# A change to a kernel

A Trainium2 kernel in raw Bass. Each change is traced through the code before it is run; then its result is given, and at the end why.

## The inputs

The reference program's inputs, by name, type and shape:

~~~text
x: float32 [32, 32, 256]
cond_2048: float32 [32, 256]
L0_cond_W_ih: float32 [256, 768]
L0_cond_W_hh: float32 [256, 768]
L0_cond_b_ih: float32 [768]
L0_cond_b_hh: float32 [768]
L0_attn_Wq: float32 [2048, 256]
L0_attn_Wk: float32 [2048, 256]
L0_attn_Wv: float32 [2048, 256]
L0_attn_Wo: float32 [256, 2048]
L0_attn_bo: float32 [256]
L0_cond2_b: float32 [256]
L0_ffn_router_w: float32 [8, 256]
L0_ffn_w1: float32 [8, 256, 128]
L0_ffn_w2: float32 [8, 256, 128]
L0_ffn_w3: float32 [8, 128, 256]
~~~

## The kernel

This version passes the check below. Parts that the changes do not touch are left out, as marked.

~~~python
from contextlib import ExitStack
import concourse.bass as bass
from concourse import mybir
F32 = mybir.dt.float32
F16 = mybir.dt.float16
U32 = mybir.dt.uint32
ALU = mybir.AluOpType
ACT = mybir.ActivationFunctionType
AX = mybir.AxisListType
P = 128
BATCH, STEPS, DIM = 32, 32, 256
TOKENS = BATCH * STEPS
KC = DIM // P
HEADS, HEAD_DIM = 32, 64
HALF = HEAD_DIM // 2
PER_GROUP = P // HALF
GROUPS = HEADS // PER_GROUP
CB = 4
CW = DIM // CB
TILE_B = P // STEPS
TILES = TOKENS // P
BH = BATCH // 2
TH = TOKENS // 2
TILES_H = TILES // 2
# ... lines 25 to 31 stand in the diff
QTILES = QT // P
SPLIT = 256.0
QKV_COLS = KC * 3 * DIM
WO_COLS = HP * DIM
W1_COLS = EXPERTS * KC * FF
W3_COLS = EXPERTS * DIM
RW_COLS = KC * EXPERTS
W1_AT, W2_AT, W3_AT = 0, W1_COLS, 2 * W1_COLS
QKV_AT = W3_AT + W3_COLS
WO_AT = QKV_AT + QKV_COLS
RW_AT = WO_AT + WO_COLS
SPLIT_COLS = RW_AT + RW_COLS
A_LOOPS = STEPS // 2
SPLIT_STEP = SPLIT_COLS // A_LOOPS
assert SPLIT_STEP * A_LOOPS == SPLIT_COLS
ROT = 6
TAB_MASK = ROT * STEPS
# ... lines 49 to 55 stand in the diff
            return ctx.enter_context(nc.sbuf_tensor(name, shape, dt))
        def pb(name, shape):
            return ctx.enter_context(nc.psum_tensor(name, shape, F32))
        def sem(name):
            return ctx.enter_context(nc.semaphore(name))
        ps_s = pb("ps_s", [P, 2, 512])
        ps_qk = pb("ps_qk", [P, 4, 512])
        ps_o = pb("ps_o", [P, 2, 512])
        xT = sb("xT", [P, KC, STEPS + 2, BATCH])
# ... lines 65 to 72 stand in the diff
        x_now = sb("x_now", [P, 2, KC, BATCH])
        state = sb("state", [P, CW])
        stateT = sb("stateT", [P, 2, KC, BATCH])
        rz = sb("rz", [P, 2 * CW])
        cand = sb("cand", [P, 3, CW])
        blend = sb("blend", [P, 4, CW])
        arena = sb("arena", [P, SPLIT_COLS])
        w_hi = sb("w_hi", [P, SPLIT_COLS], F16)
        w_lo = sb("w_lo", [P, SPLIT_COLS], F16)
        split_by = sb("split_by", [P, 1])
        raw_qkv = sb("raw_qkv", [P, QKV_COLS])
# ... lines 84 to 90 stand in the diff
        soft = sb("soft", [P, 2, TILES_H * PER_GROUP, STEPS])
        prob = sb("prob", [P, 2, TILES_H * PER_GROUP, STEPS])
        stats = sb("stats", [P, 2, 3, TILES_H * PER_GROUP])
        p_bd = sb("p_bd", [P, 2, TILES_H * PER_GROUP, P])
        o_hi = sb("o_hi", [P, HP, TOKENS], F16)
        o_lo = sb("o_lo", [P, HP, TOKENS], F16)
        qk_cols = 2 * TOKENS
# ... lines 98 to 119 stand in the diff
        iota = tab[:, TAB_IOTA:TAB_IOTA + EXPERTS]
        def qkv_w(w, kind, k):
            a = QKV_AT + (k * 3 + kind) * DIM
            return w[:, a:a + DIM]
        def over(table, n):
            return table.rearrange("p (o t) -> p o t", o=1).broadcast_to([P, n, STEPS])
# ... lines 126 to 128 left out
        consts_loaded = sem("consts_loaded")
# ... lines 130 to 133 left out
        k_diag_zeroed = sem("k_diag_zeroed")
# ... lines 135 to 137 left out
        gates_ready = sem("gates_ready")
# ... lines 139 to 149 left out
        w_headed = sem("w_headed")
        w_split = sem("w_split")
        x2_updated = sem("x2_updated")
# ... lines 153 to 161 left out
        scored = sem("scored")
# ... lines 163 to 167 left out
        rsum_ready = sem("rsum_ready")
        prob_ready = sem("prob_ready")
        prob_turned = sem("prob_turned")
        attended = sem("attended")
# ... lines 172 to 179 stand in the diff
        residual_turned = sem("residual_turned")
        residual_ready = sem("residual_ready")
        top_found = sem("top_found")
        top_cast = sem("top_cast")
        margin_ready = sem("margin_ready")
        odds_ready = sem("odds_ready")
        shares_ready = sem("shares_ready")
        picks_ready = sem("picks_ready")
        gates_summed = sem("gates_summed")
        expanded = sem("expanded")
        silu_ready = sem("silu_ready")
        hidden_ready = sem("hidden_ready")
        hidden_headed = sem("hidden_headed")
        hidden_split = sem("hidden_split")
        contracted = sem("contracted")
        combined = sem("combined")
        stored = sem("stored")
        block = ctx.enter_context(nc.Block())
        @block.sync
        def _(sp):
            sp.dma_start(xT[:, :, 0:STEPS, :], x_t).then_inc(gru_loaded, 16)
            sp.dma_start(wih[:, :, :, :], w_ih).then_inc(gru_loaded, 16)
# ... lines 202 to 213 stand in the diff
                sp.dma_start(raw_qkv[:, :], w_qkv[bass.ds(j, 1)].rearrange("o p c -> p (o c)")).then_inc(qkv_loaded, 16)
# ... lines 215 to 223 stand in the diff
                pe.matmul(ps, a_lo, b_hi, start=first, stop=False)
                pe.matmul(ps, a_hi, b_lo, start=False, stop=False)
                return pe.matmul(ps, a_hi, b_hi, start=False, stop=last)
            def gru_step(t, u):
                for c in range(CB):
                    pe.matmul(ps_o[BATCH * c:BATCH * (c + 1), u, 0:4 * CW], ones16[:, :], bias16[:, c, :],
                              start=True, stop=False, skip_group_check=True)
                pe.wait_ge(x_ready, t + 1)
                for k in range(KC):
                    for c in range(CB):
                        mm = pe.matmul(ps_o[BATCH * c:BATCH * (c + 1), u, 0:3 * CW], x_now[:, u, k, :], wih[:, k, c, :],
                                       start=False, stop=False, skip_group_check=True)
                mm.then_inc(x_projected, 1)
                pe.wait_ge(state_ready, t + 1)
                for k in range(KC):
                    for c in range(CB):
                        mm = pe.matmul(ps_o[BATCH * c:BATCH * (c + 1), u, CW:4 * CW], stateT[:, 1 - u, k, :],
                                       whh[:, k, c, :], start=False, stop=(k == KC - 1), skip_group_check=True)
                mm.then_inc(gates_ready, 1)
# ... lines 243 to 247 left out
            def project_qk(j, half):
                for pair in range(2):
# ... lines 250 to 260 left out
                    mm.then_inc(qk_projected, 1)
            def project_v(j):
                for n in range(TILES // 2):
# ... lines 264 to 274 left out
                    mm.then_inc(v_projected, 1)
            def score(g, half):
# ... lines 277 to 285 left out
                mm.then_inc(scored, 1)
            def attend(g, par, half, banks_free):
# ... lines 288 to 290 left out
                for hp in range(HP):
# ... lines 292 to 300 left out
                    mm.then_inc(attended, 1)
            def project_o(g):
                for m in range(KC):
                    for half in range(2):
                        for hp in range(HP):
                            at = WO_AT + hp * DIM + m * P
                            mm = three(ps_qk[:, 2 * m + half, :], w_hi[:, at:at + P], w_lo[:, at:at + P],
                                       o_hi[:, hp, half * TH:(half + 1) * TH], o_lo[:, hp, half * TH:(half + 1) * TH],
                                       hp == 0, hp == HP - 1)
                        mm.then_inc(o_projected, 1)
            def group(g, par, first=False, last=False):
                score(g, 0)
                score(g, 1)
                if not first:
                    pe.wait_ge(o_split, g * 4)
                    pe.wait_ge(o_w_ready, g)
                    pe.wait_ge(qk_products, g * 4 + 4)
                    project_o(g - 1)
                if not last:
                    pe.wait_ge(qk_w_ready, g + 1)
                    pe.wait_ge(x2_updated, g * 4 + 4)
                    project_qk(g + 1, 0)
                    pe.wait_ge(v_w_ready, g + 1)
                    project_v(g + 1)
                    project_qk(g + 1, 1)
                attend(g, par, 0, g * 4 + (4 if last else 8))
                attend(g, par, 1, None)
            pe.wait_ge(w_split, A_LOOPS)
            pe.wait_ge(hs_saved, STEPS + 2)
# ... lines 330 to 332 left out
            group(0, 0, first=True)
            with pe.Fori(0, (GROUPS - 2) // 2) as i:
                for par in range(2):
                    group(i * 2 + (par + 1), 1 - par)
            group(GROUPS - 1, (GROUPS - 1) % 2, last=True)
            pe.wait_ge(o_split, 4 * GROUPS)
# ... lines 339 to 350 stand in the diff
                for q in range(QTILES):
                    mm = three(ps_o[:, e % 2, q * DIM:(q + 1) * DIM],
# ... lines 353 to 385 stand in the diff
            for row in (0, 32):
# ... lines 387 to 393 stand in the diff
                    act.wait_ge(gates_ready, t + 1)
                    nc.scalar.activation(rz[:, :], ps_o[:, u, CW:3 * CW], ACT.Tanh, scale=0.5).then_inc(rz_ready, 1)
                    act.wait_ge(cand_summed, t + 1)
                    nc.scalar.activation(cand[:, 2, :], cand[:, 1, :], ACT.Tanh).then_inc(cand_ready, 1)
            for m in range(KC):
                nc.scalar.activation(x2[:, m, :, :], xT[:, m, 0:STEPS, :].rearrange("p t b -> p b t"), ACT.Identity,
                                     bias=bo_s[:, m:m + 1]).then_inc(x2_updated, 2)
            def spread_k(j, half):
                act.wait_ge(qk_rotated, j * 4 + (2 * half + 2))
                for h in range(PER_GROUP):
                    rows = slice(HALF * h, HALF * (h + 1))
                    last = nc.scalar.copy(k_bd[rows, :, half * BH:(half + 1) * BH, h, :],
                                          k_s[rows, :, half * BH:(half + 1) * BH, :])
                last.then_inc(k_spread, 1)
            def exponent(g, half):
                act.wait_ge(shifted, g * 2 + (half + 1))
                nc.scalar.activation(prob[:, half, :, :], soft[:, half, :, :], ACT.Exp).then_inc(exp_ready, 1)
            def head_o(g, n):
                act.wait_ge(attended, g * 4 + (n + 1))
                half, hp = n // 2, n % 2
                nc.scalar.copy(o_hi[:, hp, half * TH:(half + 1) * TH], ps_o[:, hp, :]).then_inc(o_headed, 1)
            def take_v(j, par):
# ... lines 416 to 424 stand in the diff
                exponent(g, 1)
# ... lines 426 to 476 stand in the diff
            dve.wait_ge(bias_ready, 2)
            nc.vector.tensor_tensor(bias16[32:64, :, :], bias_raw[32:64, :, :], bias16[32:64, :, :], ALU.subtract)\
                .then_inc(bias_ready, 1)
            dve.wait_ge(gru_loaded, 64)
            nc.vector.transpose(stateT[:, 1, :, :].rearrange("p e b -> p (e b)"), state[:, :]).then_inc(state_ready, 1)
            with dve.Fori(0, A_LOOPS) as i:
                for u in range(2):
# ... lines 484 to 492 left out
                    nc.vector.tensor_scalar(blend[:, 1, :], z, 0.5, 0.5, ALU.mult, ALU.add).then_inc(z_ready, 1)
                    dve.wait_ge(z_ready, t + 1)
                    nc.vector.tensor_tensor(blend[:, 2, :], blend[:, 1, :], state[:, :], ALU.mult).then_inc(blend_ready, 1)
                    dve.wait_ge(cand_ready, t + 1)
                    nc.vector.tensor_tensor(blend[:, 3, :], cand[:, 2, :], blend[:, 0, :], ALU.mult).then_inc(blend_ready, 1)
                    dve.wait_ge(blend_ready, t * 2 + 2)
                    nc.vector.tensor_tensor(state[:, :], blend[:, 3, :], blend[:, 2, :], ALU.add).then_inc(state_new, 1)
# ... lines 500 to 502 left out
            def rotate(j, half, pair):
# ... lines 504 to 516 left out
                nc.vector.tensor_tensor(into[:, 1, 1], src[:, 0], over(sin, BH), ALU.mult).then_inc(qk_products, 1)
# ... lines 518 to 520 left out
            def softmax_front(g, half):
                dve.wait_ge(scored, g * 2 + (half + 1))
                nc.vector.tensor_tensor(soft[:, half, :, :], ps_s[:, half, :].rearrange("p (r t) -> p r t", t=STEPS),
                                        over(mask, rows), ALU.add).then_inc(masked, 1)
# ... lines 525 to 530 left out
            def softmax_back(g, half):
                dve.wait_ge(exp_ready, g * 2 + (half + 1))
                nc.vector.tensor_reduce(stats[:, half, 1, :], prob[:, half, :, :], AX.X, ALU.add).then_inc(sum_ready, 1)
# ... lines 534 to 539 left out
                for b in range(TILE_B):
                    part = slice(STEPS * b, STEPS * (b + 1))
                    last = nc.vector.transpose(p_bd[part, half, :, STEPS * b:STEPS * (b + 1)], soft[part, half, :, :])
                last.then_inc(prob_turned, 1)
            def tail_o(g, n):
                half, hp = n // 2, n % 2
                dve.wait_ge(o_headed, g * 4 + (n + 1))
                cols = slice(half * TH, (half + 1) * TH)
                nc.vector.tensor_tensor(o_lo[:, hp, cols], ps_o[:, hp, :], o_hi[:, hp, cols], ALU.subtract)\
                    .then_inc(o_split, 1)
            def add_o(g):
                dve.wait_ge(x2_updated, g * 4 + 4)
                for m in range(KC):
                    for half in range(2):
                        dve.wait_ge(o_projected, g * 4 + (2 * m + half + 1))
# ... lines 555 to 561 stand in the diff
            def group(g, first=False, last=False):
                softmax_front(g, 0)
                softmax_front(g, 1)
                if not first:
                    add_o(g - 1)
                softmax_back(g, 0)
                if not last:
                    rotate(g + 1, 0, 0)
                    rotate(g + 1, 0, 1)
                softmax_back(g, 1)
                if not last:
                    rotate(g + 1, 1, 0)
                    rotate(g + 1, 1, 1)
                for n in range(4):
                    tail_o(g, n)
            group(0, first=True)
# ... lines 578 to 656 stand in the diff
            nc.gpsimd.memset(xT[:, :, STEPS:STEPS + 2, :], 0.0).then_inc(o_w_ready, 1)
            nc.gpsimd.memset(p_bd[:, :, :, :], 0.0).then_inc(pool_set, 1)
            pool.wait_ge(pool_set, 1)
            pool.wait_ge(gru_loaded, 64)
            for u in range(2):
                nc.gpsimd.tensor_copy(x_now[:, u, :, :], xT[:, :, u, :]).then_inc(x_ready, 1)
            pool.wait_ge(first_loaded, 16)
            with pool.Fori(0, A_LOOPS) as i:
                cols = bass.ds(i * SPLIT_STEP, SPLIT_STEP)
                for u in range(2):
# ... lines 667 to 675 left out
                    if u == 0:
                        nc.gpsimd.tensor_tensor(arena[:, cols], arena[:, cols],
                                                split_by[:, 0:1].broadcast_to([P, SPLIT_STEP]), ALU.mult).then_inc(w_scaled, 1)
                    pool.wait_ge(hs_hi_saved, t + 1)
                    nc.gpsimd.tensor_tensor(lo, stateT[:, u, :, :], hi, ALU.subtract).then_inc(hs_saved, 1)
                    if u == 0:
                        pool.wait_ge(w_scaled, i + 1)
                        nc.gpsimd.tensor_copy(w_hi[:, cols], arena[:, cols]).then_inc(w_headed, 1)
# ... lines 684 to 687 left out
            def add_products(j, half, pair):
# ... lines 689 to 692 left out
                nc.gpsimd.tensor_tensor(into, both[:, 0], both[:, 1], ALU.add).then_inc(qk_rotated, 1)
# ... lines 694 to 696 left out
            def split_cols(raw, head, tail, order, ready):
# ... lines 698 to 700 left out
                nc.gpsimd.tensor_tensor(head, raw, by, ALU.mult).then_inc(w_headed, 1)
                pool.wait_ge(w_headed, order)
                nc.gpsimd.tensor_tensor(raw, raw, by, ALU.mult).then_inc(w_scaled, 1)
                pool.wait_ge(w_scaled, order)
                nc.gpsimd.tensor_tensor(tail, raw, head, ALU.subtract).then_inc(ready, 1)
# ... lines 706 to 714 left out
            def split_o(j, order):
                pool.wait_ge(o_loaded, j * 16)
                pool.wait_ge(o_projected, j * 4)
                split_cols(raw_o[:, :], w_hi[:, WO_AT:WO_AT + WO_COLS], w_lo[:, WO_AT:WO_AT + WO_COLS], order, o_w_ready)
            def products(j, half):
                for pair in range(2):
                    add_products(j, half, pair)
            def group(g, order, first=False, last=False):
# ... lines 723 to 728 stand in the diff
                if not last:
                    split_qk(g + 2, order + (1 if first else 2))
            products(0, 0)
            split_v(1, A_LOOPS + 1)
            products(0, 1)
            split_qk(1, A_LOOPS + 2)
            group(0, A_LOOPS + 3, first=True)
            with pool.Fori(1, GROUPS - 2) as g:
# ... lines 737 to 753 stand in the diff
    cos, sin = np.cos(angle).astype(np.float32), np.sin(angle).astype(np.float32)
    t = np.zeros((P, TAB_COLS), np.float32)
    for pair, scale in enumerate((HEAD_DIM ** -0.5 / SPLIT, 1.0 / SPLIT)):
        for n, table in enumerate((cos, sin, -sin)):
            at = (3 * pair + n) * STEPS
            t[:, at:at + STEPS] = np.tile(table * np.float32(scale), (P // HALF, 1))
# ... lines 760 to 764 left out
def kernel(**inputs):
# ... lines 766 to 769 left out
    con = np.ascontiguousarray
    x_t = con(a["x"].transpose(2, 1, 0).reshape(KC, P, STEPS, BATCH).transpose(1, 0, 2, 3))
    h0 = con(a["cond_2048"].reshape(BATCH, CB, CW).transpose(1, 0, 2).reshape(P, CW))
    w_ih = con(a["L0_cond_W_ih"].reshape(KC, P, 3, CB, CW).transpose(1, 0, 3, 2, 4)[:, :, :, [2, 0, 1]]
# ... lines 774 to 776 left out
    w_hh = con(state_rows(a["L0_cond_W_hh"]).reshape(P, KC, 3, CB, CW).transpose(0, 1, 3, 2, 4)
               .reshape(P, KC, CB, 3 * CW))
    bi, bh = (a[n].reshape(3, CB, CW) for n in ("L0_cond_b_ih", "L0_cond_b_hh"))
    gate_bias = np.zeros((2, CB, 4 * CW), np.float32)
# ... lines 781 to 786 left out
    qkv = np.stack([rotary_rows(a["L0_attn_Wq"]), rotary_rows(a["L0_attn_Wk"]),
                    a["L0_attn_Wv"].reshape(GROUPS, VW, DIM)], 1)
    qkv = qkv.transpose(0, 3, 1, 2)
    qkv = con(np.stack([state_rows(w) for w in qkv]).reshape(GROUPS, P, QKV_COLS))
    w_o = con(a["L0_attn_Wo"].T.reshape(GROUPS, HP, P, DIM).transpose(0, 2, 1, 3).reshape(GROUPS, P, WO_COLS))
    def up(w):
        return w.reshape(EXPERTS, KC, P, FF).transpose(2, 0, 1, 3).reshape(P, W1_COLS)
# ... lines 794 to 804 stand in the diff
    args = [nc.dram_tensor(f"{n}_dram", v.shape, mybir.dt.from_np(v.dtype), kind="ExternalInput").ap()
            for n, v in arrays.items()]
    out = nc.dram_tensor("out_dram", (QUARTERS, QTILES, P, DIM), F32, kind="ExternalOutput").ap()
    block_kernel(nc, *args, out)
    r = _run(nc, [{f"{n}_dram": v for n, v in arrays.items()}], core_ids=[0])
    return r.results[0]["out_dram"].reshape(BATCH, STEPS, DIM)
~~~

## The check

Each version is built for the chip and then run in the instruction-level simulator with its race detector on. The run must end, and the outputs must be finite and agree with the reference within bounds. A version can fail by a data race, a semaphore race, a deadlock, NaN or inf, wrong values, a read of memory that it has not written, or a refusal by the build. The simulator fills memory that was never written with NaN and refuses most reads of bytes that still belong to an earlier tile.

## Change 1, to the kernel above

~~~diff
--- before.py
+++ after.py
@@ -25,7 +25,7 @@
 HP = PER_GROUP // 2
 VW = PER_GROUP * HEAD_DIM
 EXPERTS, FF = 8, 128
-TAPS = STEPS
+CH_GROUPS = DIM // CB
 QUARTERS = 4
 QB = BATCH // QUARTERS
 QT = TOKENS // QUARTERS
@@ -49,7 +49,7 @@
 TAB_IDENT = TAB_MASK + STEPS
 TAB_IOTA = TAB_IDENT + P
 TAB_COLS = TAB_IOTA + EXPERTS
-def block_kernel(nc: bass.Bass, x_t, h0, w_ih, w_hh, gate_bias, w_first, w_qkv, w_o, bo, tables, taps, conv_b, out):
+def block_kernel(nc: bass.Bass, x_t, h0, w_ih, w_hh, gate_bias, w_first, w_qkv, w_o, bo, tables, w_conv, conv_b, out):
     ctx = ExitStack()
     with ctx:
         def sb(name, shape, dt=F32):
@@ -65,8 +65,8 @@
         x2 = sb("x2", [P, KC, BATCH, STEPS])
         hs_hi = sb("hs_hi", [P, KC, BATCH, STEPS], F16)
         hs_lo = sb("hs_lo", [P, KC, BATCH, STEPS], F16)
-        wih = sb("wih", [P, KC, CB, 3 * CW])
-        whh = sb("whh", [P, KC, CB, 3 * CW])
+        w_gru = sb("w_gru", [P, 2, KC, CB, 3 * CW])
+        wih, whh = w_gru[:, 0], w_gru[:, 1]
         bias_raw = sb("bias_raw", [P, CB, 4 * CW])
         bias16 = sb("bias16", [P, CB, 4 * CW], F16)
         ones16 = sb("ones16", [P, BATCH], F16)
@@ -84,7 +84,6 @@
         raw_o = sb("raw_o", [P, WO_COLS])
         tab = sb("tab", [P, TAB_COLS])
         bo_s = sb("bo_s", [P, KC])
-        taps_s = sb("taps_s", [P, KC, TAPS])
         conv_bs = sb("conv_bs", [P, KC])
         k_bd = sb("k_bd", [P, 2, BATCH, PER_GROUP, STEPS])
         v_s = sb("v_s", [P, 2, TILES, VW])
@@ -98,22 +97,29 @@
         q_s = arena[:, 0:qk_cols].rearrange("p (a b t) -> p a b t", a=2, b=BATCH)
         k_s = arena[:, qk_cols:2 * qk_cols].rearrange("p (a b t) -> p a b t", a=2, b=BATCH)
         prods = arena[:, 2 * qk_cols:4 * qk_cols].rearrange("p (u n c) -> p u n c", u=2, n=2)
-        c_f = k_bd[:, :, :, :, :].rearrange("p a b h t -> p (a b h t)")
-        x2_q = c_f[:, 0:KC * QT].rearrange("p (m c) -> p m c", m=KC)
-        y_f = c_f[:, 512:512 + KC * QT].rearrange("p (m b t) -> p m b t", m=KC, b=QB)
-        gate_f = c_f[:, 1024:1536].rearrange("p (u c) -> p u c", u=2)
-        hid_f = c_f[:, 1536:2048].rearrange("p (u c) -> p u c", u=2)
-        out_f = c_f[:, 2048:2560].rearrange("p (q c) -> p q c", q=QTILES)
-        y_hi = sb("y_hi", [P, KC, QT], F16)
-        y_lo = sb("y_lo", [P, KC, QT], F16)
+        conv_raw = w_gru[:, :, :, :, :].rearrange("p a k c g -> p (a k c g)")[:, 0:CH_GROUPS * STEPS]\
+            .rearrange("p (g t) -> p g t", g=CH_GROUPS)
+        conv_w = xT[:, :, :, :].rearrange("p k t b -> p (k t b)")[:, 0:CH_GROUPS * STEPS].bitcast(F16)\
+            .rearrange("p (g t n) -> p g t n", g=CH_GROUPS, n=2)
+        conv_bd = k_bd[:, :, :, :, :].rearrange("p a b h t -> p (a b h t)").bitcast(F16)\
+            .rearrange("p (g c t n) -> p g c t n", g=CH_GROUPS, c=CB, n=2)
+        x_turned_f = arena[:, 0:qk_cols].rearrange("p (m b c) -> p m b c", m=KC, b=BATCH)
+        y_turned_f = arena[:, qk_cols:2 * qk_cols].rearrange("p (m b t) -> p m b t", m=KC, b=BATCH)
+        out_f = arena[:, 2 * qk_cols:3 * qk_cols].rearrange("p (n c) -> p n c", n=TILES)
+        at = 3 * qk_cols
+        gate_f = arena[:, at:at + 2 * QT].rearrange("p (u c) -> p u c", u=2)
+        hid_f = arena[:, at + 2 * QT:at + 4 * QT].rearrange("p (u c) -> p u c", u=2)
+        xc_hi = hs_hi[:, :, :, :].rearrange("p m a b -> p m (a b)")
+        xc_lo = hs_lo[:, :, :, :].rearrange("p m a b -> p m (a b)")
+        y_hi, y_lo = o_hi, o_lo
         hid_hi = sb("hid_hi", [P, 2, QT], F16)
         hid_lo = sb("hid_lo", [P, 2, QT], F16)
-        logits = sb("logits", [P, QTILES, EXPERTS])
-        top = sb("top", [P, QTILES, 8])
-        top_at = sb("top_at", [P, QTILES, 8], U32)
-        top_f = sb("top_f", [P, QTILES, 8])
-        route = sb("route", [P, QTILES, 4])
-        pick = sb("pick", [P, QTILES, 3, EXPERTS])
+        logits = sb("logits", [P, TILES, EXPERTS])
+        top = sb("top", [P, TILES, 8])
+        top_at = sb("top_at", [P, TILES, 8], U32)
+        top_f = sb("top_f", [P, TILES, 8])
+        route = sb("route", [P, TILES, 4])
+        pick = sb("pick", [P, TILES, 3, EXPERTS])
         rot = [tab[:, n * STEPS:(n + 1) * STEPS] for n in range(ROT)]
         mask = tab[:, TAB_MASK:TAB_MASK + STEPS]
         ident = tab[:, TAB_IDENT:TAB_IDENT + P]
@@ -172,8 +178,16 @@
         o_headed = sem("o_headed")
         o_split = sem("o_split")
         o_projected = sem("o_projected")
-        quarter_copied = sem("quarter_copied")
-        conv_step = [sem(f"conv_step{m}") for m in range(KC)]
+        conv_loaded = sem("conv_loaded")
+        conv_w_headed = sem("conv_w_headed")
+        conv_w_split = sem("conv_w_split")
+        conv_bd_act = sem("conv_bd_act")
+        conv_bd_pool = sem("conv_bd_pool")
+        x_turned = sem("x_turned")
+        x_headed = sem("x_headed")
+        x_split = sem("x_split")
+        convolved = sem("convolved")
+        y_turned = sem("y_turned")
         y_headed = sem("y_headed")
         y_split = sem("y_split")
         routed = sem("routed")
@@ -202,12 +216,13 @@
             sp.dma_start(state[:, :], h0).then_inc(gru_loaded, 16)
             sp.dma_start(whh[:, :, :, :], w_hh).then_inc(gru_loaded, 16)
             sp.dma_start(tab[:, :], tables).then_inc(consts_loaded, 16)
-            sp.dma_start(taps_s[:, :, :], taps).then_inc(consts_loaded, 16)
             sp.dma_start(conv_bs[:, :], conv_b).then_inc(consts_loaded, 16)
             sp.dma_start(bo_s[:, :], bo).then_inc(consts_loaded, 16)
             sp.dma_start(arena[:, :], w_first).then_inc(first_loaded, 16)
             sp.dma_start(raw_qkv[:, :], w_qkv[0]).then_inc(qkv_loaded, 16)
             sp.dma_start(raw_o[:, :], w_o[0]).then_inc(o_loaded, 16)
+            sp.wait_ge(gates_ready, STEPS)
+            sp.dma_start(conv_raw, w_conv).then_inc(conv_loaded, 16)
             with sp.Fori(1, GROUPS - 1) as j:
                 sp.wait_ge(v_w_ready, j)
                 sp.wait_ge(qk_w_ready, j)
@@ -215,9 +230,10 @@
                 sp.wait_ge(o_w_ready, j + 1)
                 sp.dma_start(raw_o[:, :], w_o[bass.ds(j, 1)].rearrange("o p c -> p (o c)")).then_inc(o_loaded, 16)
             with sp.Fori(0, QUARTERS) as n:
-                sp.wait_ge(combined, n * (QTILES * EXPERTS) + QTILES * EXPERTS)
-                sp.dma_start(out[bass.ds(n, 1)].rearrange("o q p c -> p (o q) c"), out_f).then_inc(stored, 16)
-            sp.wait_ge(stored, 16 * (QUARTERS + 1))
+                sp.wait_ge(combined, n * EXPERTS + EXPERTS)
+                sp.dma_start(out[bass.ds(n, 1)].rearrange("o q p c -> p (o q) c"), out_f[:, bass.ds(n * QTILES, QTILES), :])\
+                    .then_inc(stored, 16)
+            sp.wait_ge(stored, 16 * QUARTERS)
         @block.tensor
         def _(pe):
             def three(ps, a_hi, a_lo, b_hi, b_lo, first, last):
@@ -339,12 +355,30 @@
             pe.wait_ge(x2_updated, 4 * GROUPS)
             pe.wait_ge(o_w_ready, GROUPS)
             project_o(GROUPS - 1)
-            def expand(e):
-                for n, at in enumerate((W1_AT, W2_AT)):
+            def turn_residual(tiles):
+                for tile in tiles:
+                    bank = (ps_s, ps_o)[tile // TILES_H]
+                    at = tile % TILES_H * DIM
+                    for m in range(KC):
+                        a, b = divmod(at + m * P, 512)
+                        mm = pe.matmul(bank[:, a, b:b + P], x2[:, m, tile * TILE_B:(tile + 1) * TILE_B, :], ident,
+                                       start=True, stop=True)
+                mm.then_inc(residual_turned, 1)
+            def convolve(m):
+                pe.wait_ge(x_split, m + 1)
+                for d in range(STEPS):
+                    w = conv_bd[:, m * STEPS + d].rearrange("p c t n -> p (c t) n")
+                    cols = slice(d * BATCH, (d + 1) * BATCH)
+                    a, b = divmod(d * BATCH, 512)
+                    mm = three(ps_qk[:, 2 * m + a, b:b + BATCH], w[:, :, 0], w[:, :, 1],
+                               xc_hi[:, m, cols], xc_lo[:, m, cols], True, True)
+                mm.then_inc(convolved, 1)
+            def expand(n, e):
+                for i, at in enumerate((W1_AT, W2_AT)):
                     for k in range(KC):
                         a = at + (e * KC + k) * FF
-                        mm = three(ps_s[:, e % 2, n * QT:(n + 1) * QT], w_hi[:, a:a + FF], w_lo[:, a:a + FF],
-                                   y_hi[:, k, :], y_lo[:, k, :], k == 0, k == KC - 1)
+                        mm = three(ps_s[:, e % 2, i * QT:(i + 1) * QT], w_hi[:, a:a + FF], w_lo[:, a:a + FF],
+                                   y_hi[:, k, bass.ds(n * QT, QT)], y_lo[:, k, bass.ds(n * QT, QT)], k == 0, k == KC - 1)
                 mm.then_inc(expanded, 1)
             def contract(e):
                 a = W3_AT + e * DIM
@@ -353,33 +387,41 @@
                                hid_hi[:, e % 2, q * P:(q + 1) * P], hid_lo[:, e % 2, q * P:(q + 1) * P],
                                w_hi[:, a:a + DIM], w_lo[:, a:a + DIM], True, True)
                 mm.then_inc(contracted, 1)
-            pe.wait_ge(consts_loaded, 64)
+            pe.wait_ge(consts_loaded, 48)
             pe.wait_ge(x2_updated, 4 * GROUPS + 4)
-            with pe.Fori(0, QUARTERS) as n:
-                pe.wait_ge(quarter_copied, n + 1)
-                for q in range(QTILES):
-                    for m in range(KC):
-                        mm = pe.matmul(ps_qk[:, 1, q * DIM + m * P:q * DIM + (m + 1) * P],
-                                       x2_q[:, m, q * P:(q + 1) * P], ident, start=True, stop=True)
-                mm.then_inc(residual_turned, 1)
-                pe.wait_ge(y_split, n + 1)
-                for q in range(QTILES):
-                    for k in range(KC):
-                        a = RW_AT + k * EXPERTS
-                        mm = three(ps_qk[:, 0, q * EXPERTS:(q + 1) * EXPERTS],
-                                   y_hi[:, k, q * P:(q + 1) * P], y_lo[:, k, q * P:(q + 1) * P],
-                                   w_hi[:, a:a + EXPERTS], w_lo[:, a:a + EXPERTS], k == 0, k == KC - 1)
-                mm.then_inc(routed, 1)
-                for e in range(EXPERTS + 2):
-                    if e < EXPERTS:
-                        if e >= 2:
-                            pe.wait_ge(hidden_ready, n * EXPERTS + (e - 1))
-                        expand(e)
-                    if e >= 2:
+            turn_residual(range(TILES_H))
+            pe.wait_ge(conv_bd_act, 1)
+            pe.wait_ge(conv_bd_pool, 2)
+            convolve(0)
+            turn_residual(range(TILES_H, TILES))
+            convolve(1)
+            pe.wait_ge(y_split, KC)
+            for tile in range(TILES):
+                for k in range(KC):
+                    a = RW_AT + k * EXPERTS
+                    mm = three(ps_qk[:, 0, tile * EXPERTS:(tile + 1) * EXPERTS],
+                               y_hi[:, k, tile * P:(tile + 1) * P], y_lo[:, k, tile * P:(tile + 1) * P],
+                               w_hi[:, a:a + EXPERTS], w_lo[:, a:a + EXPERTS], k == 0, k == KC - 1)
+            mm.then_inc(routed, 1)
+            pe.wait_ge(residual_ready, 2)
+            def experts(n, first=False):
+                for e in range(EXPERTS):
+                    if not (first and e < 2):
+                        pe.wait_ge(hidden_ready, n * EXPERTS + (e - 1))
+                    expand(n, e)
+                    if not (first and e < 2):
                         pe.wait_ge(hidden_split, n * EXPERTS + (e - 1))
-                        if e >= 4:
-                            pe.wait_ge(combined, n * (QTILES * EXPERTS) + QTILES * (e - 3))
-                        contract(e - 2)
+                        if not (first and e < 4):
+                            pe.wait_ge(combined, n * EXPERTS + (e - 3))
+                        contract((e - 2) % EXPERTS)
+            experts(0, first=True)
+            with pe.Fori(1, QUARTERS) as n:
+                experts(n)
+            for e in range(EXPERTS - 2, EXPERTS):
+                at = (QUARTERS - 1) * EXPERTS + e
+                pe.wait_ge(hidden_split, at + 1)
+                pe.wait_ge(combined, at - 1)
+                contract(e)
         @block.scalar
         def _(act):
             act.wait_ge(bias_zeroed, 1)
@@ -387,7 +429,7 @@
                 act.dma_start(bias_raw[row:row + 2, :, :], gate_bias).then_inc(bias_loaded, 16)
             nc.scalar.preload_act_table(ACT.Exp)
             act.wait_ge(gru_loaded, 64)
-            act.wait_ge(consts_loaded, 64)
+            act.wait_ge(consts_loaded, 48)
             with act.Fori(0, A_LOOPS) as i:
                 for u in range(2):
                     t = i * 2 + u
@@ -416,9 +458,9 @@
                 for n in range(TILES // 2):
                     act.wait_ge(v_projected, j * 4 + (n + 1))
                     nc.scalar.copy(v_s[:, par, 2 * n:2 * n + 2, :], ps_o[:, n % 2, :]).then_inc(v_ready, 1)
-            act.wait_ge(k_diag_zeroed, 1)
+            act.wait_ge(k_diag_zeroed, 2)
+            take_v(0, 0)
             spread_k(0, 0)
-            take_v(0, 0)
             spread_k(0, 1)
             def group(g, par, last=False):
                 exponent(g, 0)
@@ -426,51 +468,62 @@
                 if not last:
                     take_v(g + 1, 1 - par)
                     spread_k(g + 1, 0)
-                head_o(g, 0)
+                for n in range(3):
+                    head_o(g, n)
                 if not last:
                     spread_k(g + 1, 1)
-                for n in range(1, 4):
-                    head_o(g, n)
+                head_o(g, 3)
             group(0, 0)
             with act.Fori(0, (GROUPS - 2) // 2) as i:
                 for par in range(2):
                     group(i * 2 + (par + 1), 1 - par)
-            group(GROUPS - 1, (GROUPS - 1) % 2, last=True)
+            exponent(GROUPS - 1, 0)
+            exponent(GROUPS - 1, 1)
+            act.wait_ge(conv_w_split, 1)
+            for c in range(2):
+                rows = slice(STEPS * c, STEPS * (c + 1))
+                last = nc.scalar.copy(conv_bd[rows, :, c], conv_w[rows, :, :, :])
+            last.then_inc(conv_bd_act, 1)
+            for n in range(4):
+                head_o(GROUPS - 1, n)
             nc.scalar.preload_act_table(ACT.Silu)
-            act.wait_ge(x2_updated, 4 * GROUPS + 4)
-            nc.scalar.copy(x2_q, x2[:, :, 0:QB, :].rearrange("p m b t -> p m (b t)")).then_inc(quarter_copied, 1)
-            def quarter(n, more):
-                for m in range(KC):
-                    act.wait_ge(conv_step[m], n * TAPS + TAPS)
-                nc.scalar.copy(y_hi[:, :, :], y_f.rearrange("p m b t -> p m (b t)")).then_inc(y_headed, 1)
-                act.wait_ge(residual_turned, n + 1)
-                act.wait_ge(stored, n * 16 + 16)
-                nc.scalar.copy(out_f, ps_qk[:, 1, :]).then_inc(residual_ready, 1)
-                if more:
-                    nc.scalar.copy(x2_q, x2[:, :, bass.ds(n * QB + QB, QB), :].rearrange("p m b t -> p m (b t)"))\
-                        .then_inc(quarter_copied, 1)
-                act.wait_ge(margin_ready, n + 1)
-                nc.scalar.activation(route[:, :, 1:2], route[:, :, 0:1], ACT.Tanh, scale=0.5 / SPLIT).then_inc(odds_ready, 1)
-                for e in range(EXPERTS + 1):
-                    if e < EXPERTS:
-                        act.wait_ge(expanded, n * EXPERTS + (e + 1))
-                        if e >= 2:
-                            act.wait_ge(hidden_ready, n * EXPERTS + (e - 1))
-                        nc.scalar.activation(gate_f[:, e % 2, :], ps_s[:, e % 2, 0:QT], ACT.Silu, scale=1.0 / SPLIT)\
-                            .then_inc(silu_ready, 1)
-                    if e >= 1:
-                        act.wait_ge(hidden_ready, n * EXPERTS + e)
-                        if e >= 3:
-                            act.wait_ge(contracted, n * EXPERTS + (e - 2))
-                        nc.scalar.copy(hid_hi[:, (e - 1) % 2, :], hid_f[:, (e - 1) % 2, :]).then_inc(hidden_headed, 1)
-            with act.Fori(0, QUARTERS - 1) as n:
-                quarter(n, True)
-            quarter(QUARTERS - 1, False)
+            for m in range(KC):
+                act.wait_ge(x_turned, m + 1)
+                nc.scalar.copy(xc_hi[:, m, :].rearrange("p (c b) -> p b c", b=BATCH), x_turned_f[:, m]).then_inc(x_headed, 1)
+            for half in range(2):
+                act.wait_ge(residual_turned, half + 1)
+                bank = (ps_s, ps_o)[half]
+                nc.scalar.copy(out_f[:, half * TILES_H:(half + 1) * TILES_H, :].rearrange("p n c -> p (n c)"),
+                               bank[:, :, :].rearrange("p a c -> p (a c)")).then_inc(residual_ready, 1)
+            for m in range(KC):
+                act.wait_ge(y_turned, m + 1)
+                nc.scalar.activation(y_hi[:, m, :], y_turned_f[:, m].rearrange("p b t -> p (b t)"), ACT.Identity,
+                                     bias=conv_bs[:, m:m + 1]).then_inc(y_headed, 1)
+            act.wait_ge(margin_ready, 1)
+            nc.scalar.activation(route[:, :, 1:2], route[:, :, 0:1], ACT.Tanh, scale=0.5 / SPLIT).then_inc(odds_ready, 1)
+            def silu(n, e, first):
+                act.wait_ge(expanded, n * EXPERTS + (e + 1))
+                if not (first and e < 2):
+                    act.wait_ge(hidden_ready, n * EXPERTS + (e - 1))
+                nc.scalar.activation(gate_f[:, e % 2, :], ps_s[:, e % 2, 0:QT], ACT.Silu, scale=1.0 / SPLIT)\
+                    .then_inc(silu_ready, 1)
+            def head_hidden(n, e, first):
+                act.wait_ge(hidden_ready, n * EXPERTS + (e + 1))
+                if not (first and e < 2):
+                    act.wait_ge(contracted, n * EXPERTS + (e - 1))
+                nc.scalar.copy(hid_hi[:, e % 2, :], hid_f[:, e % 2, :]).then_inc(hidden_headed, 1)
+            def quarter(n, first=False):
+                for e in range(EXPERTS):
+                    silu(n, e, first)
+                    head_hidden(n, e, first)
+            quarter(0, first=True)
+            with act.Fori(1, QUARTERS) as n:
+                quarter(n)
         @block.vector
         def _(dve):
             nc.vector.memset(bias_raw[:, :, :], 0.0).then_inc(bias_zeroed, 1)
             nc.vector.memset(ones16[:, :], 1.0).then_inc(bias_ready, 1)
-            nc.vector.memset(k_bd[:, 0, :, :, :], 0.0).then_inc(stored, 16)
+            nc.vector.memset(k_bd[:, 0, :, :, :], 0.0).then_inc(k_diag_zeroed, 1)
             nc.vector.memset(k_bd[:, 1, :, :, :], 0.0).then_inc(k_diag_zeroed, 1)
             dve.wait_ge(bias_loaded, 32)
             nc.vector.tensor_copy(bias16[:, :, :], bias_raw[:, :, :]).then_inc(bias_ready, 1)
@@ -555,7 +608,7 @@
                         part = x2[:, m, half * BH:(half + 1) * BH, :].rearrange("p b t -> p (b t)")
                         nc.vector.scalar_tensor_tensor(part, ps_qk[:, 2 * m + half, :], 1.0 / (SPLIT * SPLIT), part,
                                                        ALU.mult, ALU.add).then_inc(x2_updated, 1)
-            dve.wait_ge(consts_loaded, 64)
+            dve.wait_ge(consts_loaded, 48)
             for half in range(2):
                 for pair in range(2):
                     rotate(0, half, pair)
@@ -578,79 +631,93 @@
             with dve.Fori(1, GROUPS - 1) as g:
                 group(g)
             group(GROUPS - 1, last=True)
+            def turn_x(m):
+                dve.wait_ge(x2_updated, 4 * GROUPS + 2 * (m + 1))
+                nc.vector.transpose(x_turned_f[:, m].rearrange("p b c -> p (b c)"), x2[:, m, :, :].rearrange("p b t -> p (b t)"))\
+                    .then_inc(x_turned, 1)
+            def tail_x(m):
+                dve.wait_ge(x_headed, m + 1)
+                nc.vector.tensor_tensor(xc_lo[:, m, :].rearrange("p (c b) -> p b c", b=BATCH), x_turned_f[:, m],
+                                        xc_hi[:, m, :].rearrange("p (c b) -> p b c", b=BATCH), ALU.subtract)\
+                    .then_inc(x_split, 1)
+            def turn_y(m):
+                dve.wait_ge(convolved, m + 1)
+                nc.vector.transpose(y_turned_f[:, m], ps_qk[:, 2 * m:2 * m + 2, :].rearrange("p a (c b) -> p b (a c)", b=BATCH))\
+                    .then_inc(y_turned, 1)
+            def tail_y(m):
+                dve.wait_ge(y_headed, m + 1)
+                nc.vector.scalar_tensor_tensor(y_lo[:, m, :], y_turned_f[:, m].rearrange("p b t -> p (b t)"),
+                                               conv_bs[:, m:m + 1], y_hi[:, m, :], ALU.add, ALU.subtract).then_inc(y_split, 1)
             add_o(GROUPS - 1)
-            x2_qv = x2_q.rearrange("p m (b t) -> p m b t", b=QB)
-            def convolve(n, lags):
-                for lag in lags:
-                    for m in range(KC):
-                        w = taps_s[:, m, TAPS - 1 - lag:TAPS - lag]
-                        if lag == 0:
-                            nc.vector.tensor_scalar(y_f[:, m], x2_qv[:, m], w, conv_bs[:, m:m + 1], ALU.mult, ALU.add)\
-                                .then_inc(conv_step[m], 1)
-                            continue
-                        dve.wait_ge(conv_step[m], n * TAPS + lag)
-                        nc.vector.scalar_tensor_tensor(y_f[:, m, :, lag:], x2_qv[:, m, :, 0:STEPS - lag], w,
-                                                       y_f[:, m, :, lag:], ALU.mult, ALU.add).then_inc(conv_step[m], 1)
-            def choose(n):
-                dve.wait_ge(routed, n + 1)
-                nc.vector.tensor_copy(logits[:, :, :], ps_qk[:, 0, 0:QTILES * EXPERTS].rearrange("p (q e) -> p q e", q=QTILES))
-                dve.drain()
-                for q in range(QTILES):
-                    nc.vector.max(top[:, q, :], logits[:, q, :])
-                dve.drain()
-                for q in range(QTILES):
-                    nc.vector.max_index(top_at[:, q, :], top[:, q, :], logits[:, q, :]).then_inc(top_found, 1)
-                nc.vector.tensor_tensor(route[:, :, 0:1], top[:, :, 0:1], top[:, :, 1:2], ALU.subtract)\
-                    .then_inc(margin_ready, 1)
-                dve.wait_ge(top_found, n * QTILES + QTILES)
-                nc.vector.tensor_copy(top_f[:, :, :], top_at[:, :, :]).then_inc(top_cast, 1)
-                dve.wait_ge(odds_ready, n + 1)
-                nc.vector.tensor_scalar(route[:, :, 2:3], route[:, :, 1:2], 0.5 / SPLIT, 0.5 / SPLIT, ALU.mult, ALU.add)
-                nc.vector.tensor_scalar(route[:, :, 3:4], route[:, :, 1:2], -0.5 / SPLIT, 0.5 / SPLIT, ALU.mult, ALU.add)\
-                    .then_inc(shares_ready, 1)
-                dve.wait_ge(top_cast, n + 1)
-                dve.wait_ge(shares_ready, n + 1)
-                for q in range(QTILES):
-                    for s in range(2):
-                        last = nc.vector.tensor_scalar(pick[:, q, s, :], iota, top_f[:, q, s:s + 1], route[:, q, 2 + s:3 + s],
-                                                       ALU.is_equal, ALU.mult)
-                last.then_inc(picks_ready, 1)
-                dve.wait_ge(picks_ready, n + 1)
-                nc.vector.tensor_tensor(pick[:, :, 2, :], pick[:, :, 0, :], pick[:, :, 1, :], ALU.add).then_inc(gates_summed, 1)
-                dve.wait_ge(gates_summed, n + 1)
-            def hidden(n, e):
+            turn_x(0)
+            turn_x(1)
+            tail_x(0)
+            tail_x(1)
+            turn_y(0)
+            turn_y(1)
+            tail_y(0)
+            tail_y(1)
+            dve.wait_ge(routed, 1)
+            nc.vector.tensor_copy(logits[:, :, :], ps_qk[:, 0, 0:TILES * EXPERTS].rearrange("p (q e) -> p q e", q=TILES))
+            dve.drain()
+            for q in range(TILES):
+                nc.vector.max(top[:, q, :], logits[:, q, :])
+            dve.drain()
+            nc.vector.tensor_tensor(route[:, :, 0:1], top[:, :, 0:1], top[:, :, 1:2], ALU.subtract)\
+                .then_inc(margin_ready, 1)
+            for q in range(TILES):
+                nc.vector.max_index(top_at[:, q, :], top[:, q, :], logits[:, q, :]).then_inc(top_found, 1)
+            dve.wait_ge(top_found, TILES)
+            nc.vector.tensor_copy(top_f[:, :, :], top_at[:, :, :]).then_inc(top_cast, 1)
+            dve.wait_ge(odds_ready, 1)
+            nc.vector.tensor_scalar(route[:, :, 2:3], route[:, :, 1:2], 0.5 / SPLIT, 0.5 / SPLIT, ALU.mult, ALU.add)
+            nc.vector.tensor_scalar(route[:, :, 3:4], route[:, :, 1:2], -0.5 / SPLIT, 0.5 / SPLIT, ALU.mult, ALU.add)\
+                .then_inc(shares_ready, 1)
+            dve.wait_ge(top_cast, 1)
+            dve.wait_ge(shares_ready, 1)
+            for q in range(TILES):
+                for s in range(2):
+                    last = nc.vector.tensor_scalar(pick[:, q, s, :], iota, top_f[:, q, s:s + 1], route[:, q, 2 + s:3 + s],
+                                                   ALU.is_equal, ALU.mult)
+            last.then_inc(picks_ready, 1)
+            dve.wait_ge(picks_ready, 1)
+            nc.vector.tensor_tensor(pick[:, :, 2, :], pick[:, :, 0, :], pick[:, :, 1, :], ALU.add).then_inc(gates_summed, 1)
+            def hidden(n, e, first):
                 dve.wait_ge(silu_ready, n * EXPERTS + (e + 1))
-                if e >= 2:
+                if not (first and e < 2):
                     dve.wait_ge(hidden_split, n * EXPERTS + (e - 1))
                 nc.vector.scalar_tensor_tensor(hid_f[:, e % 2, :], ps_s[:, e % 2, QT:2 * QT], 1.0 / SPLIT,
                                                gate_f[:, e % 2, :], ALU.mult, ALU.mult).then_inc(hidden_ready, 1)
-            def combine(n, e):
-                dve.wait_ge(contracted, n * EXPERTS + (e + 1))
-                if e == 0:
-                    dve.wait_ge(residual_ready, n + 1)
-                else:
-                    dve.wait_ge(combined, n * (QTILES * EXPERTS) + QTILES * e)
+            def tail_hidden(n, e):
+                dve.wait_ge(hidden_headed, n * EXPERTS + (e + 1))
+                nc.vector.tensor_tensor(hid_lo[:, e % 2, :], hid_f[:, e % 2, :], hid_hi[:, e % 2, :], ALU.subtract)\
+                    .then_inc(hidden_split, 1)
+            def combine(n, e, contracted_by, first):
+                dve.wait_ge(contracted, contracted_by)
+                if not (first and e == 0):
+                    dve.wait_ge(combined, contracted_by - 1)
                 for q in range(QTILES):
-                    nc.vector.scalar_tensor_tensor(out_f[:, q, :], ps_o[:, e % 2, q * DIM:(q + 1) * DIM],
-                                                   pick[:, q, 2, e:e + 1], out_f[:, q, :], ALU.mult, ALU.add)\
-                        .then_inc(combined, 1)
-            def quarter(n, more):
-                choose(n)
-                for e in range(EXPERTS + 2):
-                    if e < EXPERTS:
-                        hidden(n, e)
-                    if more and e < EXPERTS:
-                        if e == 0:
-                            dve.wait_ge(quarter_copied, n + 2)
-                            dve.wait_ge(y_split, n + 1)
-                        convolve(n + 1, range(TAPS // EXPERTS * e, TAPS // EXPERTS * (e + 1)))
+                    tile = bass.ds(n * QTILES + q, 1)
+                    row = out_f[:, tile, :].rearrange("p o c -> p (o c)")
+                    last = nc.vector.scalar_tensor_tensor(row, ps_o[:, e % 2, q * DIM:(q + 1) * DIM],
+                                                          pick[:, tile, 2, e:e + 1].rearrange("p o c -> p (o c)"), row,
+                                                          ALU.mult, ALU.add)
+                last.then_inc(combined, 1)
+            def quarter(n, first=False):
+                for e in range(EXPERTS):
+                    hidden(n, e, first)
                     if e >= 2:
-                        combine(n, e - 2)
-            dve.wait_ge(quarter_copied, 1)
-            convolve(0, range(TAPS))
-            with dve.Fori(0, QUARTERS - 1) as n:
-                quarter(n, True)
-            quarter(QUARTERS - 1, False)
+                        combine(n, e - 2, n * EXPERTS + (e - 1), first)
+                    elif not first:
+                        combine(n - 1, EXPERTS + e - 2, n * EXPERTS + (e - 1), False)
+                    tail_hidden(n, e)
+            dve.wait_ge(gates_summed, 1)
+            dve.wait_ge(residual_ready, 2)
+            quarter(0, first=True)
+            with dve.Fori(1, QUARTERS) as n:
+                quarter(n)
+            for e in range(EXPERTS - 2, EXPERTS):
+                combine(QUARTERS - 1, e, (QUARTERS - 1) * EXPERTS + (e + 1), False)
         @block.gpsimd
         def _(pool):
             nc.gpsimd.memset(split_by[:, :], SPLIT).then_inc(hs_saved, 2)
@@ -723,6 +790,13 @@
                 if not first:
                     split_o(g, order)
                 products(g + 1, 0)
+                if last:
+                    pool.wait_ge(conv_loaded, 16)
+                    pool.wait_ge(x2_updated, 4)
+                    nc.gpsimd.tensor_copy(conv_w[:, :, :, 0], conv_raw).then_inc(conv_w_headed, 1)
+                    pool.wait_ge(conv_w_headed, 1)
+                    nc.gpsimd.tensor_tensor(conv_w[:, :, :, 1], conv_raw, conv_w[:, :, :, 0], ALU.subtract)\
+                        .then_inc(conv_w_split, 1)
                 if not last:
                     split_v(g + 2, order + (0 if first else 1))
                 products(g + 1, 1)
@@ -737,17 +811,13 @@
                 group(g, g * 3 + (A_LOOPS + 2))
             order = 3 * (GROUPS - 2) + A_LOOPS + 2
             group(GROUPS - 2, order, last=True)
+            pool.wait_ge(scored, 2 * GROUPS)
+            pool.wait_ge(conv_w_split, 1)
+            for c in range(2, CB):
+                rows = slice(STEPS * c, STEPS * (c + 1))
+                nc.gpsimd.tensor_copy(conv_bd[rows, :, c], conv_w[rows, :, :, :]).then_inc(conv_bd_pool, 1)
+                pool.wait_ge(conv_bd_pool, c - 1)
             split_o(GROUPS - 1, order + 1)
-            def quarter(n):
-                pool.wait_ge(y_headed, n + 1)
-                nc.gpsimd.tensor_tensor(y_lo[:, :, :], y_f.rearrange("p m b t -> p m (b t)"), y_hi[:, :, :], ALU.subtract)\
-                    .then_inc(y_split, 1)
-                for e in range(EXPERTS):
-                    pool.wait_ge(hidden_headed, n * EXPERTS + (e + 1))
-                    nc.gpsimd.tensor_tensor(hid_lo[:, e % 2, :], hid_f[:, e % 2, :], hid_hi[:, e % 2, :], ALU.subtract)\
-                        .then_inc(hidden_split, 1)
-            with pool.Fori(0, QUARTERS) as n:
-                quarter(n)
 def _tables(np):
     inv = (1.0 / 10000.0 ** (np.arange(0, HEAD_DIM, 2, dtype=np.float32) / np.float32(HEAD_DIM))).astype(np.float32)
     angle = (np.arange(STEPS, dtype=np.float32)[None, :] * inv[:, None]).astype(np.float32)
@@ -794,11 +864,15 @@
     w_first = con(np.concatenate([
         up(a["L0_ffn_w1"]), up(a["L0_ffn_w2"]), a["L0_ffn_w3"].transpose(1, 0, 2).reshape(P, W3_COLS),
         qkv[0], w_o[0], a["L0_ffn_router_w"].T.reshape(KC, P, EXPERTS).transpose(1, 0, 2).reshape(P, RW_COLS)], 1))
+    padded = np.zeros((DIM, 2 * STEPS - 1), np.float32)
+    padded[:, STEPS - 1:] = a["cond_2048"].T[:, ::-1]
+    w_conv = np.stack([padded[:, STEPS - 1 - s:2 * STEPS - 1 - s] for s in range(STEPS)])
+    w_conv = con(w_conv.reshape(STEPS, KC, CB, STEPS, STEPS).transpose(2, 0, 1, 3, 4).reshape(P, CH_GROUPS, STEPS))
     arrays = {
         "x_t": x_t, "h0": h0, "w_ih": w_ih, "w_hh": w_hh, "gate_bias": gate_bias, "w_first": w_first,
         "w_qkv": con(qkv[1:]), "w_o": con(w_o[1:]),
         "bo": con(a["L0_attn_bo"].reshape(KC, P).T), "tables": _tables(np),
-        "taps": con(a["cond_2048"].T.reshape(KC, P, TAPS).transpose(1, 0, 2)),
+        "w_conv": w_conv,
         "conv_b": con(a["L0_cond2_b"].reshape(KC, P).T),
     }
     nc = _bacc.Bacc("TRN2", target_bir_lowering=False, num_devices=1)
~~~

### Trace

1. Hunks, in order.
- `TAPS` becomes `CH_GROUPS` = 256/4 = 64; the `taps` argument becomes `w_conv`.
- `wih` and `whh` become views of one `w_gru`; `taps_s` goes.
- New views: `conv_raw` on `w_gru`, `conv_w` on `xT`, `conv_bd` on `k_bd`, `x_turned_f`/`y_turned_f`/`out_f`/`gate_f`/`hid_f` on `arena`, `xc_hi/lo` on `hs_hi/lo`, `y_hi/lo` on `o_hi/lo`. Router tiles grow from 2 to 8.
- Ten conv semaphores replace `quarter_copied` and `conv_step`.
- SP: three constant loads, one `w_conv` load, stores in slices of `out_f`.
- PE: `turn_residual`, `convolve`, one routing pass, experts pipelined across quarters.
- ACT: initial and group orders change; diagonal copies, new tail.
- DVE: `k_diag_zeroed` twice, turns and tails, `hidden`/`tail_hidden`/`combine` rewritten.
- Pool: weight split, two diagonal copies, quarter loop removed.
- Host: `w_conv`.

2. Sizes. `w_gru` has 2·2·4·192 = 3072 words, `conv_raw` takes 2048. `xT` has 2·34·32 = 2176 words, `conv_w` takes 2048 (4096 F16 = 64·32·2). `k_bd` has 8192 words = 16384 F16 = 64·4·32·2. `arena` has 8208 columns; `hid_f` ends at 6144+1024 = 7168. Separate tiles shrink by 256 + 2048 B and grow by 192 + 576 + 96 + 576 = 1440 B, so space does not tighten.

3. Constants. `tab`, `conv_bs` and `bo_s` give 48; the printed waits in PE, ACT and DVE all say 48. `stored` loses the memset's 16 and SP waits `16 * QUARTERS` = 64 from four stores. `k_diag_zeroed` gets two DVE increments and ACT waits for 2. These counts agree.

4. Can the `conv_raw` load overwrite live GRU weights? SP waits `gates_ready` ≥ 32. The last increment is on the last `whh` matmul of t = 31; the Trainium skill's TensorE page says matmuls complete in program order, so the earlier `wih` reads are over too.

5. Is `xT` free when Pool writes `conv_w`? `pool.wait_ge(x2_updated, 4)` needs both ACT activations, 2 each. The other printed readers are Pool's `x_now` copies, which Pool's own later wait `pool.wait_ge(w_headed, order)` in `split_cols` covers. `conv_w[..., 1]` follows the `conv_w_headed` wait, and both copiers wait `conv_w_split`.

6. Is `conv_bd` truly block diagonal? The word index is g·128 + c·32 + t; in `k_bd` it is (a b)·128 + h·32 + t, with row block h holding only column block h. The off-diagonal words are the memset zeros, and an FP32 zero is two FP16 zeros. The diagonals c = 0,1 come from ACT and c = 2,3 from Pool, over all g, t and n. Last readers are score(7): ACT passed `shifted` 16, which follows `scored` 16 through DVE; Pool waits `scored, 2 * GROUPS`. `conv_bd_pool` becomes 1 then 2, waited as 1 then 2, and PE waits for 2 and `conv_bd_act` 1.

7. Does the mathematics match? `padded[ch, 31+lag]` = taps[31-lag]; row s holds `padded[31-s+t]`, so lag = t-s, zero for t < s. The host transpose gives partition (cblk, s), group (m, d). `turn_x` yields partition (cblk, s), free (b, d); `xc_hi` stores (d b). Matmul d multiplies its 32 columns by group `m * STEPS + d` and yields partition (c, t), column b, at bank 2m + (32d div 512). `turn_y` reads [b, (a c)] at step 32 with a step 512 = 16·32, and blockwise transposition gives partition cblk·32+d, free (b, t). That is the channel layout the router needs.
Each `three` in one bank starts afresh, clearing bits only; finished columns keep their data, as the PSUM page states.

8. Are the arena and F16 views free? `x_turned_f` on `q_s`: DVE has passed `scored` 16. `y_turned_f` on `k_s`: `spread_k` preceded that score. `out_f` on `prods`: Pool's last products preceded it too, and ACT follows `shifted`. The last `hs_hi/lo` readers are PE projections before score(7). The last `o_hi/lo` readers are project_o(7), before `convolved`. Each is closed by one of these chains.

9. `turn_x(m)` waits 32+2(m+1): 34, 36. The initial 4 plus 28 for seven groups makes 32, and add_o(7) adds two per m. Correct. `tail_x` and `tail_y` read data DVE wrote, but after `x_headed`/`y_headed`, which ACT posts only after the turn. `tail_y` adds the bias before subtracting `y_hi`, which ACT produced with the same bias.

10. PSUM in the tail. `turn_residual(0..3)` fills ps_s after x2_updated 36, hence after DVE's softmax reads; tiles 4..7 fill ps_o, after tail_o(7). convolve(1) uses banks 2,3 while turn_y(0) reads 0,1. Routing writes ps_qk bank 0 after `y_split` 2, by which turn_y has passed. Experts wait `residual_ready` 2 before touching ps_s or ps_o.

11. Pipeline with G = 8n+e. Expand G waits hidden_ready G-1, so bank G%2 was freed by hidden G-2. G = 8: waits 7, correct. Contract G waits hidden_split G+1 and combined G-1. G = 6 occurs at n=1, e=0: hidden_split 7, combined 5, index `(0-2) % 8` = 6. The end issues G = 30, 31 with 31/29 and 32/30. G = 0, 1 omit combined, covered by `residual_ready`.
ACT silu G waits hidden_ready G-1; head G waits contracted G-1, which frees `hid_hi`. DVE hidden G waits hidden_split G-1; combine G waits contracted G+1 and combined G. Is `hid_lo` free at tail_hidden(G)? combine(G-2) just before waited contracted G-1, so contract G-2 has read it.

12. A cycle? At G: expand, silu, hidden, then contract(G-2), needing only split G-1 and combined G-3, both from earlier trips; then combine(G-2), head(G), tail(G). Contract(G-2) follows expand(G), whose hidden_ready is older. No cycle. SP's n-th wait is 8n+8, after eight combines; the increment is on the second `q` instruction of a FIFO engine.

13. Reordered ACT work: `spread_k(g+1,1)` before head_o(g,3) needs rotate(g+1,1), issued by DVE before any tail_o, and Pool products that need no head_o. take_v(0,0) first needs only projected V. PE's opening lines are left out. Pool's split_o(7) after `scored` 16 supplies o_w_ready 8 while PE needs 7 before project_o(6): memset plus splits 1..6 gives 7. Pool's conv wait needs only `gates_ready` and x2 4. No ring here.

14. Operands. Diagonal copies start at partitions 0, 32, 64, 96; the stationary slice `w[:, :, 0]` has 128 columns at step 2. `pick[:, tile, 2, e:e+1]` is a [P,1] pointer scalar at a register offset inside `Fori`. The Trainium skill does not say whether that form is refused; no printed line forbids it. FP16 hi/lo without scaling leaves an absolute error near 2^-25 on order-one taps, small.

15. Weighing. No ordering, value or count fault emerged. The riskiest new access is Pool's and ACT's overwrite of `k_bd`, closed by `pool.wait_ge(scored, 2 * GROUPS)` and ACT's exponent waits; the remaining doubt is the register-offset scalar and lines left out. The forecast is a pass.

Verdict before the run: it passes the check (chance of passing: 84 in 100).

### Result

The version passed the check.

## Why change 1 passed

A near version failed with a data race:

~~~text
RaceCondition: Serialization hazard (Pool instruction with Q7 core 0 reading SBUF partitions 64-79 then Pool instruction with Q7 core 4 reading SBUF partitions 64-79): the earlier instruction is Pool instruction #264 and engine Pool is only synchronized with Pool instructions through #263 when the current instruction issues; two Q7 cores both reading, or both writing, the same 16 SBUF partitions at the same time can corrupt data and hang the Pool engine (seen on trn2 hardware). Make the Pool engine wait for the earlier instruction's completion before it issues the current one.
Earlier instruction:
[cut]
~~~

From that version to this one:

~~~diff
--- before.py
+++ after.py
@@ -392,5 +392,5 @@
             turn_residual(range(TILES_H))
             pe.wait_ge(conv_bd_act, 1)
-            pe.wait_ge(conv_bd_pool, 1)
+            pe.wait_ge(conv_bd_pool, 2)
             convolve(0)
             turn_residual(range(TILES_H, TILES))
@@ -816,6 +816,6 @@
             for c in range(2, CB):
                 rows = slice(STEPS * c, STEPS * (c + 1))
-                last = nc.gpsimd.tensor_copy(conv_bd[rows, :, c], conv_w[rows, :, :, :])
-            last.then_inc(conv_bd_pool, 1)
+                nc.gpsimd.tensor_copy(conv_bd[rows, :, c], conv_w[rows, :, :, :]).then_inc(conv_bd_pool, 1)
+                pool.wait_ge(conv_bd_pool, c - 1)
             split_o(GROUPS - 1, order + 1)
 def _tables(np):
~~~

The weak place is Pool's change of start partition. The copies in `for c in range(2, CB):` start at partitions 64 and 96, while `split_o(GROUPS - 1, order + 1)` works on all 128. By the message, two Q7 cores reading the same 16 partitions at once can corrupt data and hang Pool. Cores count from the operand's start: for c = 2, core 0 reads 64-79 of `conv_w`; in a 128-partition instruction core 4 reads 64-79.

The near version put one increment on the last copy and gave Pool no wait on it. The waits on `o_loaded` and `o_projected` in `split_o` do not cover those copies. The message's #264 is likely the c = 2 copy and the later instruction likely the first `tensor_tensor` in `split_cols`; it names neither by line.

Here each copy increments `conv_bd_pool`, and `pool.wait_ge(conv_bd_pool, c - 1)` waits for 1, then 2, so both are complete before `split_o` issues. PE's wait rises to 2 to match the two increments. On the way in, the waits for `scored` 16 and `conv_w_split` 1 order the earlier full-width Pool work before the c = 2 copy. The GPSIMD page agrees that consecutive Pool instructions are no barrier between cores; the read-read rule comes from the message.

On a chip. No chip run of this version is shown, and a pass in the simulator leaves that open.

The trace in hindsight. The forecast was right. Step 6 recorded the deciding counts, `conv_bd_pool` 1 then 2 with Pool waits 1 then 2, but only for the data handed to PE; no step asked which core serves partitions 64-79 in the c = 2 copy and which in `split_o`. Step 15 therefore ranked the `k_bd` overwrite as riskiest and missed the core overlap. Step 14 is false in "absolute error near 2^-25 on order-one taps": for a value in [1, 2) the head leaves up to 2^-11, and the FP16 tail rounds by up to 2^-23. The other counts recompute, among them 1440 B, 34/36, 7/5 and 31/29. The pass settles step 14's doubt that the builder might refuse the register-offset scalar. Step 13 left PE's unprinted opening lines open.

To carry over. When a Pool instruction on a partition slice starting above 0 sits beside a full-width one, map the cores from each start partition and check that Pool itself waits for the earlier instruction, even if both only read.
